# A change to a kernel

A Trainium2 kernel in Tile for eight cores. Each change is traced through the code before it is run; then its result is given, and at the end why.

## The inputs

From the reference program:

~~~python
kernel_name = 'mk_cond_seq_d1_seqx_r4_6c8ee7'
~~~

The reference program's inputs, by name, type and shape, before any split over the cores:

~~~text
x: bfloat16 [32, 256, 288]
cond_1152: bfloat16 [32, 288]
L0_cond_W_qkv: bfloat16 [288, 864]
L0_cond_b_qkv: bfloat16 [864]
L0_cond_W_proj: bfloat16 [288, 288]
L0_cond_b_proj: bfloat16 [288]
L0_cond_W_fc1: bfloat16 [288, 1152]
L0_cond_b_fc1: bfloat16 [1152]
L0_cond_W_fc2: bfloat16 [1152, 288]
L0_cond_b_fc2: bfloat16 [288]
L0_cond_W_ada: bfloat16 [288, 1728]
L0_cond_b_ada: bfloat16 [1728]
~~~

## The kernel

This version passes the check below. Parts that the changes do not touch are left out, as marked.

~~~python
from concourse import mybir
import concourse.bass as bass
from concourse.libnrt import ArmIdentity
from concourse.kernels.custom_comms.operand import get_peer_info
ET = mybir.EngineType
AF = mybir.ActivationFunctionType
ALU = mybir.AluOpType
BF = mybir.dt.bfloat16
F32 = mybir.dt.float32
NB = 4
C = 288
H = 16
D = 18
FF = 1152
NC_ARMS = 128
SHIFT = 40.0
RC_LO, RC_HI = 1e-30, 1e25
PIECES = [(0, 0, 1), (0, 1, 2), (1, 0, 2), (2, 0, 2), (3, 0, 1), (3, 1, 2)]
def input_shard_spec():
    sh = ("core_a", "core_b", "hbm")
    return {"x": (sh, None, None), "cond_1152": (sh, None)}
class Plan:
    LAT = 130
    FILL, COLD = 150, 5100.0
    def __init__(self, fill, busy=None, free=None):
        self.ops, self.fill = [], fill
        self.busy, self.free = dict(busy or {}), list(free or [0.0] * 8)
        self.cold = busy is not None and free is None
    def add(self, eng, dur, fn, deps, rank, take=(), give=()):
        self.ops.append((eng, dur, fn, [d for d in deps if d is not None], rank, take, give))
        return len(self.ops) - 1
    def place(self, take, t):
        free, used, units = self.free, set(), []
        for size in take:
            if size == 2:
                cand = [(max(free[2 * p], free[2 * p + 1]), p, (2 * p, 2 * p + 1)) for p in range(4)
                        if free[2 * p] is not None and free[2 * p + 1] is not None and 2 * p not in used]
            else:
                cand = [(free[k], -k if free[k ^ 1] is None else 8 - k, (k,)) for k in range(8)
                        if free[k] is not None and k not in used]
            if not cand:
                return None
            at, _, banks = min((max(f + self.LAT, t), o, u) for f, o, u in cand)
            t = max(t, at)
            used.update(banks)
            units.append(banks)
        return t, units
    def emit(self):
        ops, n = self.ops, len(self.ops)
# ... lines 50 to 53 left out
                users[d].append(i)
        ready = {i for i in range(n) if not left[i]}
        def start(i):
            eng, _, _, deps, _, take, _ = ops[i]
            t = busy.get(eng, 0.0)
            for d in deps:
                t = max(t, fin[d] + (self.LAT if ops[d][0] != eng else 0 if eng == "PE" else 60))
            return self.place(take, t) if take else (t, [])
        self.fin = fin
        order, done = [], 0
        while done < n:
            best = {}
            for i in ready:
                at = start(i)
                if at is not None:
                    key = (at[0], ops[i][4], i, at[1])
                    if ops[i][0] not in best or key < best[ops[i][0]]:
                        best[ops[i][0]] = key
            t, _, i, got = min(best.values())
            eng, dur, _, _, _, take, give = ops[i]
            if eng == "PE":
                t0 = busy.get(eng, 0.0)
                cold = self.cold and t < self.COLD
                idle = [(f, -k) for k, f in enumerate(free) if f is not None and f + self.LAT <= t0]
                if idle:
                    for _ in range(int((t - t0) / 213 if cold else (t - t0 - 100) / self.FILL)):
                        order.append((t0, len(order), None, -min(idle)[1]))
            done += 1
            fin[i] = busy[eng] = t + dur
            ready.discard(i)
            units[i] = got
# ... lines 85 to 95 left out
        for _, _, i, bank in sorted(order, key=lambda o: o[:2]):
# ... lines 97 to 103 left out
def kernel(tc, ins, outs):
    nc = tc.nc
    x, cond = ins["x"], ins["cond_1152"]
    wqkv_d, bqkv_d = ins["L0_cond_W_qkv"], ins["L0_cond_b_qkv"]
    wproj_d, bproj_d = ins["L0_cond_W_proj"], ins["L0_cond_b_proj"]
    wfc1_d, bfc1_d = ins["L0_cond_W_fc1"], ins["L0_cond_b_fc1"]
# ... lines 110 to 113 left out
    PSUM = bass.MemoryType.PSUM
    with (
        tc.tile_pool(name="const", bufs=1) as cp,
        tc.tile_pool(name="work", bufs=2) as wp,
        tc.tile_pool(name="small", bufs=6) as sp,
        tc.tile_pool(name="dram", bufs=1, space=bass.MemoryType.DRAM) as dp,
        tc.tile_pool(name="psum", bufs=1, space=PSUM) as pp,
    ):
        PS = pp.tile([128, 8, 512], F32, name="PS")
        PB = PS[:].bitcast(BF)
        cin = cp.tile([4, C], BF, name="cin")
        xt = [cp.tile([128, 2, C], BF, name=f"xt{b}") for b in range(NB)]
        wada = cp.tile([97, 3, 6 * C], BF, name="wada")
        wqkv = cp.tile([96, 3, 3 * C], BF, name="wqkv")
        wpad = cp.tile([96, 3, 2, H, 32], BF, name="wpad")
        wproj = cp.tile([97, 3, C], BF, name="wproj")
        wfc1 = cp.tile([128, 3, FF], BF, name="wfc1")
        wfc2 = cp.tile([128, 9, C], BF, name="wfc2")
        brow = cp.tile([1, 2 * C], BF, name="brow")
        browp = cp.tile([1, 2, H, 32], BF, name="browp")
        qkb = cp.tile([128, 4, 2, 1], F32, name="qkb")
        bvb = cp.tile([128, C], BF, name="bvb")
        bf1b = cp.tile([128, 9], BF, name="bf1b")
        bf1 = cp.tile([128, 9], F32, name="bf1")
        bf2 = cp.tile([128, C], BF, name="bf2")
        gb2 = cp.tile([128, NB, C], BF, name="gb2")
        warm = cp.tile([128, 256], BF, name="warm")
        ident = cp.tile([128, 128], BF, name="ident")
        mhalf = cp.tile([128, 2, 1], F32, name="mhalf")
        one = cp.tile([128, 1], F32, name="one")
        oneb = cp.tile([1, 1], BF, name="oneb")
        csT = cp.tile([97, 3, 4], BF, name="csT")
        aone = cp.tile([128, 2, 3, 4], F32, name="aone")
        adaT = cp.tile([128, 4, 3, 4], F32, name="adaT")
        grow = cp.tile([4, 2, C], BF, name="grow")
        gdram = dp.tile([4, 2, C], BF, name="gdram")
        gbc = cp.tile([128, NB, 2, C], BF, name="gbc")
        wpj = cp.tile([97, NB, 3, C], BF, name="wpj")
        hT = [cp.tile([96, 3, 256], BF, name=f"hT{b}") for b in range(NB)]
        h2T = [cp.tile([128, 3, 512], BF, name=f"h2T{p}") for p in range(2)]
        oT = [cp.tile([97, 3, 256], BF, name=f"oT{b}") for b in range(NB)]
        vt = [cp.tile([128, 2, H, D + 1], BF, name=f"vt{b}") for b in range(NB)]
        x2 = [cp.tile([128, 2, C], BF, name=f"x2{b}") for b in range(NB)]
        x2g = [cp.tile([128, 2, C], BF, name=f"x2g{b}") for b in range(NB)]
        mine = [cp.tile([128, 2, C], BF, name=f"mine{b}") for b in range(NB)]
        rcall = cp.tile([128, NB, 2, H, 1], F32, name="rcall")
        every = [cp.tile([128, 7, j1 - j0, C], BF, name=f"every{b}_{j0}") for b, j0, j1 in PIECES]
        q0, q1 = nc.sync, nc.scalar
        def rows(w, p):
            return w.rearrange("(k p) n -> p k n", p=p)
        def load_split(dst, w):
            q0.dma_start(out=dst[:, 0:2, :], in_=rows(w[0:256, :], 128))
            for i in range(4):
                q0.dma_start(out=dst[32 * i:32 * i + 32, 2, :], in_=w[256:288, :])
        q1.dma_start(out=cin[:], in_=cond[:, :])
        q1.dma_start(out=brow[0:1, 0:2 * C], in_=bqkv_d[None, 0:2 * C])
        q0.dma_start(out=xt[0][:], in_=x[0].rearrange("(p j) c -> p j c", j=2))
        q0.dma_start(out=wada[0:96, :, 0:2 * C], in_=rows(wada_d, 96)[:, :, 0:2 * C])
        q0.dma_start(out=wada[96:97, 2, :], in_=bada_d[None, :])
        q0.dma_start(out=wqkv[:], in_=rows(wqkv_d, 96))
        q0.dma_start(out=bvb[:], in_=bqkv_d[2 * C:3 * C].partition_broadcast(128))
        for b in range(1, NB):
            q0.dma_start(out=xt[b][:], in_=x[b].rearrange("(p j) c -> p j c", j=2))
        q0.dma_start(out=wada[0:96, :, 2 * C:6 * C], in_=rows(wada_d, 96)[:, :, 2 * C:6 * C])
        q0.dma_start(out=wproj[0:96, :, :], in_=rows(wproj_d, 96))
        q0.dma_start(out=wproj[96:97, 2, :], in_=bproj_d[None, :])
        q0.dma_start(out=bf2[:], in_=bfc2_d[:].partition_broadcast(128))
        load_split(wfc1, wfc1_d)
        q0.dma_start(out=bf1b[:], in_=bfc1_d.rearrange("(f p) -> p f", p=128))
        q0.dma_start(out=wfc2[:], in_=rows(wfc2_d, 128))
        nc.vector.memset(warm[:], 0.0)
# ... lines 185 to 197 left out
        def kk(k):
            return 97 if k == 2 else 96
# ... lines 200 to 203 left out
        ):
            def fill(bank):
                nc.tensor.matmul(PS[:, bank, 0:256], warm[:, 0:128], warm[:, 0:256], start=True, stop=True)
            def f32(bank, *shape, p=128):
                n = 1
                for k in shape:
                    n *= k
                v = PS[0:p, bank, 0:n]
                if len(shape) == 2:
                    return v.rearrange("p (a b) -> p a b", a=shape[0])
                if len(shape) == 3:
                    return v.rearrange("p (a b c) -> p a b c", a=shape[0], b=shape[1])
                return v
            def b16(bank, a, b, p=128):
                return PB[0:p, bank, 0:a * b].rearrange("p (a b) -> p a b", a=a)
            plan = Plan(fill, {"PE": 700.0})
            def on(eng, dur, fn, deps, rank, take=(), give=()):
                return plan.add(eng, dur, fn, deps, rank, take, give)
            def arrival(t):
                return on(f"dma{t}", t, None, [], 0)
            def ada_pair(slot, v, deps, rank):
                h = {}
                if slot:
                    spans = [(0, 128, 0, 0), (0, 128, 1, 128)] + [(32 * i, 32, 2, 256) for i in range(4)]
                else:
                    spans = [(0, 96, i, 96 * i) for i in range(3)]
                top = 128 if slot else 96
                def mm(banks):
                    h["ps"] = f32(banks[0], 2, 3, 4)
                    for s in range(2):
                        for p0, m, ck, col in spans:
                            for k in range(3):
                                c0 = (v + s) * C + col
                                nc.tensor.matmul(h["ps"][p0:p0 + m, s, ck], wada[0:kk(k), k, c0:c0 + m],
                                                 csT[0:kk(k), k, :], start=k == 0, stop=k == 2)
                a = on("PE", 1000 if slot else 500, mm, deps, rank, [1])
                return on("DVE", 110, lambda: nc.vector.tensor_tensor(
                    adaT[0:top, slot:slot + 2], h["ps"][0:top], aone[0:top], op=ALU.add), [a], rank, give=[(a, 0)])
            def cond_chain(rank):
                h = {}
                def tr(banks):
                    h["ps"] = b16(banks[0], 3, 4, p=96)
                    for k in range(3):
                        nc.tensor.transpose(h["ps"][:, k, :], cin[:, k * 96:(k + 1) * 96], ident[0:4, 0:4])
                def th():
                    h["th"] = sp.tile([96, 3, 4], F32, name="th")
                    nc.scalar.activation(h["th"][:], h["ps"], AF.Tanh, scale=0.5)
                def half():
                    h["half"] = sp.tile([96, 3, 4], F32, name="half")
                    nc.vector.tensor_scalar(h["half"][:], h["ps"], 0.5, None, op0=ALU.mult)
                a = on("PE", 80, tr, [arrival(3600)], rank, [1])
                b = on("ACT", 100, th, [a], rank)
                c = on("DVE", 80, half, [a], rank)
                return on("DVE", 80, lambda: nc.vector.scalar_tensor_tensor(
                    csT[0:96, :, :], h["th"][:], 1.0, h["half"][:], op0=ALU.add, op1=ALU.mult),
                    [b, c], rank, give=[(a, 0)])
            def gates(deps, rank):
                ends = []
                for gi, v in ((0, 2), (1, 5)):
                    h = {}
                    def mm(banks, h=h, v=v):
                        h["ps"] = f32(banks[0], C, p=4)
                        for k in range(3):
                            nc.tensor.matmul(h["ps"], csT[0:kk(k), k, :], wada[0:kk(k), k, v * C:(v + 1) * C],
                                             start=k == 0, stop=k == 2)
                    a = on("PE", 450, mm, deps, rank, [1])
                    ends.append(on("DVE", 365, lambda h=h, gi=gi: nc.vector.tensor_copy(grow[:, gi, :], h["ps"]),
                                   [a], rank, give=[(a, 0)]))
# ... lines 272 to 275 left out
                return on("SP", 5500, bounce, ends, rank)
            def fold(b, deps, rank):
                def f(k):
                    nc.gpsimd.tensor_tensor(wpj[0:kk(k), b, k, :], wproj[0:kk(k), k, :],
                                            gbc[0:kk(k), b, 0, :], op=ALU.mult)
                ops = [on("Pool", 690, lambda k=k: f(k), deps, rank) for k in range(3)]
                on("DVE", 220, lambda: nc.vector.tensor_tensor(gb2[:, b], bf2[:], gbc[:, b, 1, :], op=ALU.mult),
                   deps, b + 3.2)
                return ops
            def stats(h, src, j):
                if j == 0:
                    h["mv"] = sp.tile([128, 2, 2], F32, name="mv")
                    h["st"] = sp.tile([128, 2, 6], F32, name="st")
                nc.vector.bn_stats(h["st"][:, j], src[:, j, :])
                if j == 1:
                    for i in range(2):
                        nc.vector.bn_aggr(h["mv"][:, i], h["st"][:, i])
            def rstd(h):
                h["rs"] = sp.tile([128, 2, 1], F32, name="rs")
                nc.gpsimd.tensor_scalar(h["rs"][:], h["mv"][:, :, 1:2], 1e-6, None, op0=ALU.add)
                nc.gpsimd.tensor_tensor(h["rs"][:], h["rs"][:], mhalf[:], op=ALU.pow)
            def normalize(h, src, on_dve, wide):
                xn = h["xn"] = wp.tile([128, 2, 384], BF, name="xn", bufs=6)
                if not on_dve:
                    nm = sp.tile([128, 2, 1], F32, name="nm")
                    nc.gpsimd.tensor_tensor(nm[:], h["mv"][:, :, 0:1], h["rs"][:], op=ALU.mult)
                    nc.gpsimd.tensor_scalar(nm[:], nm[:], -1.0, None, op0=ALU.mult)
                for j in range(2):
                    if wide:
                        parts = [(xn[:, j, 0:256], src[:, j, 0:256]),
                                 (xn[:, j, 256:384].rearrange("p (r c) -> p r c", r=4),
                                  src[:, j, None, 256:288].to_broadcast([128, 4, 32]))]
                    else:
                        parts = [(xn[:, j, 0:C], src[:, j])]
                    for o, i in parts:
                        if on_dve:
                            nc.vector.tensor_scalar(o, i, h["mv"][:, j, 0:1], h["rs"][:, j],
                                                    op0=ALU.subtract, op1=ALU.mult)
                        else:
                            nc.gpsimd.tensor_scalar(o, i, h["rs"][:, j], nm[:, j], op0=ALU.mult, op1=ALU.add)
            def turn(h, s_sh, bank):
                w = h["w"] = 128 if s_sh else 96
                tp = h["tp"] = b16(bank, 3, 256, p=w)
                for j in range(2):
                    for k in range(3):
                        nc.tensor.transpose(tp[:, k, j * 128:(j + 1) * 128], h["xn"][:, j, k * w:(k + 1) * w], ident[:])
            def modulate(h, dst, k, b, s_sh, eng):
                sh, sc = adaT[0:h["w"], s_sh, k, b:b + 1], adaT[0:h["w"], s_sh + 1, k, b:b + 1]
                if eng == "ACT":
                    nc.scalar.activation(dst[:, k], h["tp"][:, k], AF.Identity, bias=sh, scale=sc)
                else:
                    nc.vector.tensor_scalar(dst[:, k], h["tp"][:, k], sc, sh, op0=ALU.mult, op1=ALU.add)
            def norm_ops(src, deps, rank, on_dve, wide):
                h = {}
                a = on("DVE", 370, lambda: stats(h, src, 0), deps[:1] if wide else deps, rank)
                a = on("DVE", 530, lambda: stats(h, src, 1), [a] + deps, rank)
                a = on("Pool", 850, lambda: rstd(h), [a], rank)
                if on_dve:
                    a = on("DVE", 930 if wide else 560, lambda: normalize(h, src, True, wide), [a], rank)
                else:
                    a = on("Pool", 2000 if wide else 1600, lambda: normalize(h, src, False, wide), [a], rank)
                return h, a
            def turn_ops(h, dst, b, s_sh, deps, ada, rank, engs):
                a = on("PE", 400, lambda banks: turn(h, s_sh, banks[0]), deps, rank, [1])
                return [on(e, 320 if e == "DVE" else 450, lambda k=k, e=e: modulate(h, dst, k, b, s_sh, e),
                           [a, ada], rank, give=[(a, 0)] if k == 2 else ())
                        for k, e in enumerate(engs)]
            def h2view(b):
                return h2T[b // 2][:, :, (b % 2) * 256:(b % 2) * 256 + 256]
            def windows(src):
                return bass.AP(src.tensor, src.offset, [list(src.ap[0]), [C, 2], [D, 8], [1, D]])
            def pad_ops(k, half, eng, deps, rank):
                def f():
                    e = nc.vector if eng == "DVE" else nc.gpsimd
                    c0 = half * 8 * D
                    e.tensor_copy(wpad[:, k, :, 8 * half:8 * half + 8, 0:D], windows(wqkv[:, k, c0:c0 + 32]))
                return on(eng, 210 if eng == "DVE" else 620, f, deps, rank)
            def bias_ops(deps, rank):
                h = {}
                def mm(banks):
                    h["ps"] = f32(banks[0], 4, 2, 1)
                    for g in range(4):
                        for s in range(2):
                            nc.tensor.matmul(h["ps"][:, g, s], browp[0:1, s, 4 * g:4 * g + 4].rearrange(
                                "p h d -> p (h d)"), oneb[:], start=True, stop=True)
                def pad():
                    src = brow[0:1, 0:32]
                    nc.gpsimd.tensor_copy(
                        browp[:, :, :, 0:D],
                        bass.AP(src.tensor, src.offset, [list(src.ap[0]), [C, 2], [D, H], [1, D]]))
                a = on("Pool", 1100, pad, deps, rank)
                a = on("PE", 250, mm, [a], rank, [1])
                return on("DVE", 75, lambda: nc.vector.tensor_copy(qkb[:], h["ps"]), [a], rank, give=[(a, 0)])
            def qk_mm(h, b, g, bank):
                h["ps"] = ps = f32(bank, 2, 256)
                for s in range(2):
                    for k in range(3):
                        nc.tensor.matmul(ps[:, s, :], wpad[:, k, s, 4 * g:4 * g + 4].rearrange("p h d -> p (h d)"),
                                         hT[b][:, k, :], start=k == 0, stop=k == 2)
            def qk_out_act(h, qk, g):
                for s in range(2):
                    nc.scalar.activation(qk[:, g, s], h["ps"][:, s], AF.Identity, bias=qkb[:, g, s])
            def qk_out(h, qk, g):
                nc.vector.tensor_tensor(qk[:, g], h["ps"], qkb[:, g].to_broadcast([128, 2, 256]), op=ALU.add)
            def v_mm(h, b, j, bank):
                h["ps"] = ps = f32(bank, C)
                for k in range(3):
                    nc.tensor.matmul(ps, hT[b][:, k, j * 128:(j + 1) * 128], wqkv[:, k, 2 * C:3 * C],
                                     start=k == 0, stop=k == 2)
            def v_out(h, b, j):
                nc.vector.tensor_tensor(
                    vt[b][:, j, :, 0:D], h["ps"].rearrange("p (h d) -> p h d", h=H),
                    bvb[:].rearrange("p (h d) -> p h d", h=H), op=ALU.add)
            def score_mm(h, qk, g, banks):
                for i in range(2):
                    h[g, i] = PS[:, banks[i]:banks[i] + 2, :].rearrange("p m (t q) -> p m t q", t=2)
                for kt in range(2):
                    for m in range(4):
                        r = 32 * m
                        nc.tensor.matmul(h[g, m // 2][:, m % 2, kt, :], qk[r:r + 32, g, 1, kt * 128:(kt + 1) * 128],
                                         qk[r:r + 32, g, 0, :], start=True, stop=True)
            def score_exp(h, pt, g, i):
                h0 = 4 * g + 2 * i
                nc.scalar.activation(pt[:, h0:h0 + 2], h[g, i], AF.Exp, bias=-SHIFT, scale=D ** -0.5)
            def pv_mm(h, b, j, pt, bank):
                ops = h[j] = f32(bank, H, D + 1)
                for hd in range(H):
# ... lines 403 to 405 left out
            def pv_out(h, b, j, osb):
                nc.vector.tensor_tensor(
                    osb[:, j, :].rearrange("p (h d) -> p h d", h=H), h[j][:, :, 0:D],
                    rcall[:, b, j].to_broadcast([128, H, D]), op=ALU.mult)
            def o_turn(h, osb, bank):
                tp = h["tp"] = b16(bank, 3, 256, p=96)
                for j in range(2):
                    for k in range(3):
                        nc.tensor.transpose(tp[:, k, j * 128:(j + 1) * 128], osb[:, j, k * 96:(k + 1) * 96], ident[:])
            def proj_mm(h, b, j, bank):
                ps = h["pj", j] = f32(bank, C)
                for k in range(3):
# ... lines 418 to 423 left out
            turns = [0]
            def next_bank():
                turns[0] = (turns[0] + 1) % 8
                return turns[0]
            def exact_batch(b):
                h = {}
                qk = wp.tile([128, 4, 2, 256], BF, name="qk")
                for g in range(4):
                    qk_mm(h, b, g, next_bank())
                    qk_out(h, qk, g)
                pt = wp.tile([128, H, 2, 256], BF, name="pt")
                for hd in range(H):
                    r, g = 32 * (hd % 4), hd // 4
                    for j in range(2):
                        ps = f32(next_bank(), 256)
                        nc.tensor.matmul(ps, qk[r:r + 32, g, 0, j * 128:(j + 1) * 128], qk[r:r + 32, g, 1, :],
                                         start=True, stop=True)
                        mx = sp.tile([128, 1], F32, name="mx")
                        nc.vector.tensor_reduce(mx[:], ps, axis=mybir.AxisListType.X, op=ALU.max)
                        nc.vector.tensor_scalar(mx[:], mx[:], -(D ** -0.5), None, op0=ALU.mult)
                        pr = wp.tile([128, 256], BF, name="pr")
                        nc.scalar.activation(pr[:], ps, AF.Exp, bias=mx[:], scale=D ** -0.5)
                        tp = b16(next_bank(), 2, 128)
                        for kt in range(2):
                            nc.tensor.transpose(tp[:, kt, :], pr[:, kt * 128:(kt + 1) * 128], ident[:])
                        nc.vector.tensor_copy(pt[:, hd, :, j * 128:(j + 1) * 128], tp)
                osb = wp.tile([128, 2, C], BF, name="osb", bufs=4)
                for j in range(2):
                    pv_mm(h, b, j, pt, next_bank())
                    nc.vector.reciprocal(rcall[:, b, j], h[j][:, :, D:D + 1])
                    pv_out(h, b, j, osb)
                o_turn(h, osb, next_bank())
                nc.vector.tensor_copy(oT[b][0:96, :, :], h["tp"])
                for j in range(2):
                    proj_mm(h, b, j, next_bank())
                    proj_out(h, b, j)
                    x2g_add(b, j)
                n = {}
                stats(n, x2[b], 0)
                stats(n, x2[b], 1)
                rstd(n)
                normalize(n, x2[b], True, True)
                return n
            gls = [wp.tile([128, 9, 512], BF, name="gl") for _ in range(2)]
            def fc1_mm(h, b0, nb, f0, banks):
                toks = h2T[b0 // 2][:, :, (b0 % 2) * 256:(b0 % 2 + nb) * 256]
                for i in range(3):
                    h[f0 + i] = f32(banks[i], 256 * nb)
                for i in range(3):
                    f = f0 + i
                    for k in range(2):
                        nc.tensor.matmul(h[f], wfc1[:, k, f * 128:(f + 1) * 128], toks[:, k, :],
                                         start=k == 0, stop=False)
                for i in range(3):
                    f = f0 + i
                    r = 32 * i
                    nc.tensor.matmul(h[f], wfc1[r:r + 32, 2, f * 128:(f + 1) * 128], toks[r:r + 32, 2, :],
                                     start=False, stop=True)
            def gelu(h, b0, nb, f):
                nc.scalar.activation(gls[b0 // 2][:, f, (b0 % 2) * 256:(b0 % 2 + nb) * 256], h[f],
                                     AF.Gelu_apprx_tanh, bias=bf1[:, f:f + 1])
            def fc1_ops(b0, nb, deps, rank, first=None):
                h, ends = {}, []
                for f0 in (0, 3, 6):
                    a = on("PE", 2080 if nb == 2 else 1150, lambda banks, f0=f0: fc1_mm(h, b0, nb, f0, banks), deps,
                           rank + f0 * .01, [1, 1, 1])
                    for i in range(3):
                        f = f0 + i
                        ends.append(on("ACT", (572 if nb == 2 else 360) + (1300 if first and f == 0 else 0),
                                       lambda f=f: gelu(h, b0, nb, f), [a] + (first or []), rank + f * .001,
                                       give=[(a, i)]))
                return ends
            def fc2_mm(h, b, j, fs, bank):
                t0 = (b % 2) * 256 + j * 128
                if bank is not None:
# ... lines 499 to 501 left out
            def fc2_out(h, b, j):
                tmp = wp.tile([128, C], BF, name="tmp")
# ... lines 504 to 533 left out
            qks = [wp.tile([128, 4, 2, 256], BF, name="qk") for _ in range(0)]
# ... lines 535 to 539 left out
            pads = [[pad_ops(k, half, "DVE" if half == 0 else "Pool", [wq], -75 + half) for k in range(3)]
                    for half in range(2)]
# ... lines 542 to 544 left out
            gate1 = [None]
            def prepare(b, after):
                if b:
                    norm[b] = norm_ops(xt[b], [arr[b], after], b - 2.2, False, False)
                else:
                    norm[0] = norm_ops(xt[0], [arr[0]], -85, True, False)
                h, a = norm[b]
                turned[b] = turn_ops(h, hT[b], b, 0, [a], ada1, b - 1.4 if b else -78,
                                     ("DVE", "ACT", "DVE") if b == 0 else ("DVE",) * 3)
            prepare(0, None)
            more = {}
            late_by = 1.6
            def attend(b):
                h = {}
                ends = []
                qkh = {}
                def qk_first(h_, g, bank):
                    if "qk" not in qkh:
                        qkh["qk"] = wp.tile([128, 4, 2, 256], BF, name="qk")
                    qk_mm(h_, b, g, bank)
                for g in range(4):
                    hh = {}
                    a = on("PE", 790, lambda banks, hh=hh, g=g: qk_first(hh, g, banks[0]), turned[b] + pads[g // 2],
                           b - 0.95 + 0.25 * g, [1])
                    act = g == 3 or (b == 0 and g == 1)
                    ends.append(on("ACT" if act else "DVE", 720 if act else 605, lambda hh=hh, g=g, act=act: (
                        qk_out_act if act else qk_out)(hh, qkh["qk"], g), [a, biased], b - 0.94 + 0.25 * g,
                        give=[(a, 0)]))
                    if b == 0 and g == 1:
                        gate1[0] = ends[0]
                vds = []
                for j in range(2):
                    hv = {}
                    a = on("PE", 450, lambda banks, hv=hv, j=j: v_mm(hv, b, j, banks[0]), turned[b] + [wq], b + 0.1, [1])
                    vds.append(on("DVE", 370, lambda hv=hv, j=j: v_out(hv, b, j), [a, ones_v[b]], b + 0.11,
                                  give=[(a, 0)]))
                exs, scores = [], []
                def ex_first(g, i):
                    if "pt" not in h:
                        h["pt"] = wp.tile([128, H, 2, 256], BF, name="pt")
                    score_exp(h, h["pt"], g, i)
                for g in range(4):
                    a = on("PE", 480, lambda banks, g=g: score_mm(h, qkh["qk"], g, banks), [ends[g]], b + g * .25 - 100, [2, 2])
                    scores.append(a)
                    for i in range(2):
                        exs.append(on("ACT", 904, lambda g=g, i=i: ex_first(g, i), [a], b + g * .25 + i * .01,
                                      give=[(a, i)]))
                oms = []
                def om_first(j):
                    if "osb" not in h:
                        h["osb"] = wp.tile([128, 2, C], BF, name="osb", bufs=4)
                    pv_out(h, b, j, h["osb"])
# ... lines 597 to 602 left out
                a = on("DVE", 465, lambda: nc.vector.tensor_copy(oT[b][0:96, :, :], h["tp"]), [a, ones_o[b]],
                       b + late_by + .01, give=[(a, 0)])
# ... lines 605 to 612 left out
            bf1c = on("DVE", 70, lambda: nc.vector.tensor_copy(bf1[:], bf1b[:]), [arrival(14000)], 0.9)
            more["fold"] = [fold(b, [gbar], b + 0.5) for b in range(NB)]
            xns2, h2d, allom = [], {}, []
            for b in range(NB):
# ... lines 617 to 619 left out
                    prepare(2, turned[1][0])
                    prepare(3, turned[2][0])
                allom += oms
                h, a = norm_ops(x2[b], ds, b + late_by + .2, b == NB - 1, True)
                xns2.append(h)
                last_norm = a
                if b < 3:
                    h2d[b] = turn_ops(h, h2view(b), b, 2, [a], ada2, b + late_by + .4, ("DVE",) * 3)
            fl = {}
            def flag_vec():
                lim = sp.tile([128, NB * 2 * H], F32, name="lim")
                fl["cnt"] = sp.tile([128, 1], F32, name="cnt")
                rcf = rcall[:].rearrange("p b j h o -> p (b j h o)")
                nc.vector.tensor_scalar(lim[:], rcf, RC_LO, RC_HI, op0=ALU.max, op1=ALU.min)
                nc.vector.scalar_tensor_tensor(lim[:], lim[:], 1.0, rcf, op0=ALU.mult, op1=ALU.not_equal,
                                               accum_out=fl["cnt"][:])
            def flag_sum(banks):
                fl["ps"] = f32(banks[0], 1, p=1)
                nc.tensor.matmul(fl["ps"], fl["cnt"][:], one[:], start=True, stop=True)
            def flag_out():
                fl["flag"] = sp.tile([1, 1], mybir.dt.int32, name="flag")
                nc.vector.tensor_copy(fl["flag"][:], fl["ps"])
# ... lines 642 to 656 left out
                turned3 = turn_ops(norms[3], h2view(3), 3, 2, [earlier(last_norm)], None, -10, ("DVE", "ACT", "DVE"))
# ... lines 658 to 684 left out
~~~

## The check

Each version is built for the chip and then run in the instruction-level simulator with its race detector on. The run must end, and the outputs must be finite and agree with the reference within bounds. A version can fail by a data race, a semaphore race, a deadlock, NaN or inf, wrong values, a read of memory that it has not written, or a refusal by the build. The simulator fills memory that was never written with NaN and refuses most reads of bytes that still belong to an earlier tile. Tile gives a tile its slot at its first write; tiles of one tag take their slots in the order in which the code first writes them, while other ready work may be reordered; a deadlock over slots is found when the kernel is built. The race detector takes semaphore waits and drains, with what follows from them, as order. Queue order serves between TensorE's matmuls and transposes, except in the row-tile case below; on another engine it does not order a compute instruction's write after an earlier compute instruction's read, whatever the distance. It also counts as data races, when nothing orders them, two engines on one PSUM bank and 32-partition quadrant, reads included; two matmuls from different row tiles of one tiling mode into one bank and quadrant; and two Pool instructions in which different Q7 cores both read or both write the same 16 partitions, the cores being counted from each operand's start partition. A wait on an engine's compute instruction covers its earlier compute instructions. Most reads of SBUF or PSUM bytes last written under another tensor's name are refused, padding included.

## Change 1, to the kernel above

~~~diff
--- before.py
+++ after.py
@@ -20,14 +20,14 @@
     sh = ("core_a", "core_b", "hbm")
     return {"x": (sh, None, None), "cond_1152": (sh, None)}
 class Plan:
-    LAT = 130
+    LAT, TURN, STAY = 130, 109, 0.15
     FILL, COLD = 150, 5100.0
     def __init__(self, fill, busy=None, free=None):
         self.ops, self.fill = [], fill
         self.busy, self.free = dict(busy or {}), list(free or [0.0] * 8)
         self.cold = busy is not None and free is None
-    def add(self, eng, dur, fn, deps, rank, take=(), give=()):
-        self.ops.append((eng, dur, fn, [d for d in deps if d is not None], rank, take, give))
+    def add(self, eng, dur, fn, deps, rank, take=(), give=(), mode="ww"):
+        self.ops.append((eng, dur, fn, [d for d in deps if d is not None], rank, take, give, mode))
         return len(self.ops) - 1
     def place(self, take, t):
         free, used, units = self.free, set(), []
@@ -54,23 +54,24 @@
                 users[d].append(i)
         ready = {i for i in range(n) if not left[i]}
         def start(i):
-            eng, _, _, deps, _, take, _ = ops[i]
+            eng, _, _, deps, _, take = ops[i][:6]
             t = busy.get(eng, 0.0)
             for d in deps:
                 t = max(t, fin[d] + (self.LAT if ops[d][0] != eng else 0 if eng == "PE" else 60))
             return self.place(take, t) if take else (t, [])
         self.fin = fin
-        order, done = [], 0
+        order, done, now = [], 0, "w"
         while done < n:
             best = {}
             for i in ready:
                 at = start(i)
                 if at is not None:
-                    key = (at[0], ops[i][4], i, at[1])
+                    turns = ops[i][0] == "PE" and ops[i][7][0] != now
+                    key = (at[0], ops[i][4] + turns * self.STAY, i, at[1])
                     if ops[i][0] not in best or key < best[ops[i][0]]:
                         best[ops[i][0]] = key
             t, _, i, got = min(best.values())
-            eng, dur, _, _, _, take, give = ops[i]
+            eng, dur, _, _, _, take, give, mode = ops[i]
             if eng == "PE":
                 t0 = busy.get(eng, 0.0)
                 cold = self.cold and t < self.COLD
@@ -78,6 +79,8 @@
                 if idle:
                     for _ in range(int((t - t0) / 213 if cold else (t - t0 - 100) / self.FILL)):
                         order.append((t0, len(order), None, -min(idle)[1]))
+                dur += (mode[0] != now) * self.TURN
+                now = mode[1]
             done += 1
             fin[i] = busy[eng] = t + dur
             ready.discard(i)
@@ -124,8 +127,8 @@
         cin = cp.tile([4, C], BF, name="cin")
         xt = [cp.tile([128, 2, C], BF, name=f"xt{b}") for b in range(NB)]
         wada = cp.tile([97, 3, 6 * C], BF, name="wada")
-        wqkv = cp.tile([96, 3, 3 * C], BF, name="wqkv")
-        wpad = cp.tile([96, 3, 2, H, 32], BF, name="wpad")
+        wqkv = cp.tile([128, 3, 3 * C], BF, name="wqkv")
+        wpad = cp.tile([128, 3, 2, H, 32], BF, name="wpad")
         wproj = cp.tile([97, 3, C], BF, name="wproj")
         wfc1 = cp.tile([128, 3, FF], BF, name="wfc1")
         wfc2 = cp.tile([128, 9, C], BF, name="wfc2")
@@ -149,7 +152,7 @@
         gdram = dp.tile([4, 2, C], BF, name="gdram")
         gbc = cp.tile([128, NB, 2, C], BF, name="gbc")
         wpj = cp.tile([97, NB, 3, C], BF, name="wpj")
-        hT = [cp.tile([96, 3, 256], BF, name=f"hT{b}") for b in range(NB)]
+        hT = [cp.tile([128, 3, 256], BF, name=f"hT{b}") for b in range(NB)]
         h2T = [cp.tile([128, 3, 512], BF, name=f"h2T{p}") for p in range(2)]
         oT = [cp.tile([97, 3, 256], BF, name=f"oT{b}") for b in range(NB)]
         vt = [cp.tile([128, 2, H, D + 1], BF, name=f"vt{b}") for b in range(NB)]
@@ -161,16 +164,16 @@
         q0, q1 = nc.sync, nc.scalar
         def rows(w, p):
             return w.rearrange("(k p) n -> p k n", p=p)
-        def load_split(dst, w):
+        def load_split(dst, w, copies):
             q0.dma_start(out=dst[:, 0:2, :], in_=rows(w[0:256, :], 128))
-            for i in range(4):
+            for i in range(copies):
                 q0.dma_start(out=dst[32 * i:32 * i + 32, 2, :], in_=w[256:288, :])
         q1.dma_start(out=cin[:], in_=cond[:, :])
         q1.dma_start(out=brow[0:1, 0:2 * C], in_=bqkv_d[None, 0:2 * C])
         q0.dma_start(out=xt[0][:], in_=x[0].rearrange("(p j) c -> p j c", j=2))
         q0.dma_start(out=wada[0:96, :, 0:2 * C], in_=rows(wada_d, 96)[:, :, 0:2 * C])
         q0.dma_start(out=wada[96:97, 2, :], in_=bada_d[None, :])
-        q0.dma_start(out=wqkv[:], in_=rows(wqkv_d, 96))
+        load_split(wqkv, wqkv_d, 2)
         q0.dma_start(out=bvb[:], in_=bqkv_d[2 * C:3 * C].partition_broadcast(128))
         for b in range(1, NB):
             q0.dma_start(out=xt[b][:], in_=x[b].rearrange("(p j) c -> p j c", j=2))
@@ -178,7 +181,7 @@
         q0.dma_start(out=wproj[0:96, :, :], in_=rows(wproj_d, 96))
         q0.dma_start(out=wproj[96:97, 2, :], in_=bproj_d[None, :])
         q0.dma_start(out=bf2[:], in_=bfc2_d[:].partition_broadcast(128))
-        load_split(wfc1, wfc1_d)
+        load_split(wfc1, wfc1_d, 4)
         q0.dma_start(out=bf1b[:], in_=bfc1_d.rearrange("(f p) -> p f", p=128))
         q0.dma_start(out=wfc2[:], in_=rows(wfc2_d, 128))
         nc.vector.memset(warm[:], 0.0)
@@ -217,17 +220,13 @@
             def b16(bank, a, b, p=128):
                 return PB[0:p, bank, 0:a * b].rearrange("p (a b) -> p a b", a=a)
             plan = Plan(fill, {"PE": 700.0})
-            def on(eng, dur, fn, deps, rank, take=(), give=()):
-                return plan.add(eng, dur, fn, deps, rank, take, give)
+            def on(eng, dur, fn, deps, rank, take=(), give=(), mode="ww"):
+                return plan.add(eng, dur, fn, deps, rank, take, give, mode)
             def arrival(t):
                 return on(f"dma{t}", t, None, [], 0)
             def ada_pair(slot, v, deps, rank):
                 h = {}
-                if slot:
-                    spans = [(0, 128, 0, 0), (0, 128, 1, 128)] + [(32 * i, 32, 2, 256) for i in range(4)]
-                else:
-                    spans = [(0, 96, i, 96 * i) for i in range(3)]
-                top = 128 if slot else 96
+                spans = [(0, 128, 0, 0), (0, 128, 1, 128)] + [(32 * i, 32, 2, 256) for i in range(4 if slot else 2)]
                 def mm(banks):
                     h["ps"] = f32(banks[0], 2, 3, 4)
                     for s in range(2):
@@ -236,9 +235,9 @@
                                 c0 = (v + s) * C + col
                                 nc.tensor.matmul(h["ps"][p0:p0 + m, s, ck], wada[0:kk(k), k, c0:c0 + m],
                                                  csT[0:kk(k), k, :], start=k == 0, stop=k == 2)
-                a = on("PE", 1000 if slot else 500, mm, deps, rank, [1])
+                a = on("PE", 1000 if slot else 660, mm, deps, rank, [1])
                 return on("DVE", 110, lambda: nc.vector.tensor_tensor(
-                    adaT[0:top, slot:slot + 2], h["ps"][0:top], aone[0:top], op=ALU.add), [a], rank, give=[(a, 0)])
+                    adaT[:, slot:slot + 2], h["ps"], aone[:], op=ALU.add), [a], rank, give=[(a, 0)])
             def cond_chain(rank):
                 h = {}
                 def tr(banks):
@@ -294,19 +293,17 @@
                 h["rs"] = sp.tile([128, 2, 1], F32, name="rs")
                 nc.gpsimd.tensor_scalar(h["rs"][:], h["mv"][:, :, 1:2], 1e-6, None, op0=ALU.add)
                 nc.gpsimd.tensor_tensor(h["rs"][:], h["rs"][:], mhalf[:], op=ALU.pow)
-            def normalize(h, src, on_dve, wide):
+            def normalize(h, src, on_dve, copies):
+                h["copies"] = copies
                 xn = h["xn"] = wp.tile([128, 2, 384], BF, name="xn", bufs=6)
                 if not on_dve:
                     nm = sp.tile([128, 2, 1], F32, name="nm")
                     nc.gpsimd.tensor_tensor(nm[:], h["mv"][:, :, 0:1], h["rs"][:], op=ALU.mult)
                     nc.gpsimd.tensor_scalar(nm[:], nm[:], -1.0, None, op0=ALU.mult)
                 for j in range(2):
-                    if wide:
-                        parts = [(xn[:, j, 0:256], src[:, j, 0:256]),
-                                 (xn[:, j, 256:384].rearrange("p (r c) -> p r c", r=4),
-                                  src[:, j, None, 256:288].to_broadcast([128, 4, 32]))]
-                    else:
-                        parts = [(xn[:, j, 0:C], src[:, j])]
+                    parts = [(xn[:, j, 0:256], src[:, j, 0:256]),
+                             (xn[:, j, 256:256 + 32 * copies].rearrange("p (r c) -> p r c", r=copies),
+                              src[:, j, None, 256:288].to_broadcast([128, copies, 32]))]
                     for o, i in parts:
                         if on_dve:
                             nc.vector.tensor_scalar(o, i, h["mv"][:, j, 0:1], h["rs"][:, j],
@@ -314,26 +311,28 @@
                         else:
                             nc.gpsimd.tensor_scalar(o, i, h["rs"][:, j], nm[:, j], op0=ALU.mult, op1=ALU.add)
             def turn(h, s_sh, bank):
-                w = h["w"] = 128 if s_sh else 96
-                tp = h["tp"] = b16(bank, 3, 256, p=w)
+                h["tp"] = b16(bank, 3, 256)
                 for j in range(2):
                     for k in range(3):
-                        nc.tensor.transpose(tp[:, k, j * 128:(j + 1) * 128], h["xn"][:, j, k * w:(k + 1) * w], ident[:])
+                        w = 32 * h["copies"] if k == 2 else 128
+                        nc.tensor.transpose(h["tp"][0:w, k, j * 128:(j + 1) * 128],
+                                            h["xn"][:, j, k * 128:k * 128 + w], ident[:])
             def modulate(h, dst, k, b, s_sh, eng):
-                sh, sc = adaT[0:h["w"], s_sh, k, b:b + 1], adaT[0:h["w"], s_sh + 1, k, b:b + 1]
+                w = 32 * h["copies"] if k == 2 else 128
+                sh, sc = adaT[0:w, s_sh, k, b:b + 1], adaT[0:w, s_sh + 1, k, b:b + 1]
                 if eng == "ACT":
-                    nc.scalar.activation(dst[:, k], h["tp"][:, k], AF.Identity, bias=sh, scale=sc)
+                    nc.scalar.activation(dst[0:w, k], h["tp"][0:w, k], AF.Identity, bias=sh, scale=sc)
                 else:
-                    nc.vector.tensor_scalar(dst[:, k], h["tp"][:, k], sc, sh, op0=ALU.mult, op1=ALU.add)
-            def norm_ops(src, deps, rank, on_dve, wide):
+                    nc.vector.tensor_scalar(dst[0:w, k], h["tp"][0:w, k], sc, sh, op0=ALU.mult, op1=ALU.add)
+            def norm_ops(src, deps, rank, on_dve, copies):
                 h = {}
-                a = on("DVE", 370, lambda: stats(h, src, 0), deps[:1] if wide else deps, rank)
+                a = on("DVE", 370, lambda: stats(h, src, 0), deps[:1] if copies == 4 else deps, rank)
                 a = on("DVE", 530, lambda: stats(h, src, 1), [a] + deps, rank)
                 a = on("Pool", 850, lambda: rstd(h), [a], rank)
                 if on_dve:
-                    a = on("DVE", 930 if wide else 560, lambda: normalize(h, src, True, wide), [a], rank)
+                    a = on("DVE", 930, lambda: normalize(h, src, True, copies), [a], rank)
                 else:
-                    a = on("Pool", 2000 if wide else 1600, lambda: normalize(h, src, False, wide), [a], rank)
+                    a = on("Pool", 2000, lambda: normalize(h, src, False, copies), [a], rank)
                 return h, a
             def turn_ops(h, dst, b, s_sh, deps, ada, rank, engs):
                 a = on("PE", 400, lambda banks: turn(h, s_sh, banks[0]), deps, rank, [1])
@@ -366,25 +365,40 @@
                 a = on("Pool", 1100, pad, deps, rank)
                 a = on("PE", 250, mm, [a], rank, [1])
                 return on("DVE", 75, lambda: nc.vector.tensor_copy(qkb[:], h["ps"]), [a], rank, give=[(a, 0)])
-            def qk_mm(h, b, g, bank):
-                h["ps"] = ps = f32(bank, 2, 256)
+            def qk_mm(h, b, g0, bank):
                 for s in range(2):
-                    for k in range(3):
-                        nc.tensor.matmul(ps[:, s, :], wpad[:, k, s, 4 * g:4 * g + 4].rearrange("p h d -> p (h d)"),
-                                         hT[b][:, k, :], start=k == 0, stop=k == 2)
+                    for i in range(2):
+                        ps, g = h[g0 + i, s] = PS[:, bank + s, 256 * i:256 * i + 256], g0 + i
+                        for k in range(2):
+                            nc.tensor.matmul(ps, wpad[:, k, s, 4 * g:4 * g + 4].rearrange("p h d -> p (h d)"),
+                                             hT[b][:, k, :], start=k == 0, stop=False)
+                for i in range(2):
+                    h[g0 + i] = PS[:, bank:bank + 2, 256 * i:256 * i + 256]
+            def qk_rest(h, b, g0):
+                for g in (g0, g0 + 1):
+                    for s in range(2):
+                        r = 32 * s
+                        nc.tensor.matmul(h[g, s][0], wpad[r:r + 32, 2, s, 4 * g:4 * g + 4].rearrange("p h d -> p (h d)"),
+                                         hT[b][r:r + 32, 2, :], start=False, stop=True)
             def qk_out_act(h, qk, g):
                 for s in range(2):
-                    nc.scalar.activation(qk[:, g, s], h["ps"][:, s], AF.Identity, bias=qkb[:, g, s])
+                    nc.scalar.activation(qk[:, g, s], h[g][:, s], AF.Identity, bias=qkb[:, g, s])
             def qk_out(h, qk, g):
-                nc.vector.tensor_tensor(qk[:, g], h["ps"], qkb[:, g].to_broadcast([128, 2, 256]), op=ALU.add)
-            def v_mm(h, b, j, bank):
-                h["ps"] = ps = f32(bank, C)
-                for k in range(3):
-                    nc.tensor.matmul(ps, hT[b][:, k, j * 128:(j + 1) * 128], wqkv[:, k, 2 * C:3 * C],
-                                     start=k == 0, stop=k == 2)
+                nc.vector.tensor_tensor(qk[:, g], h[g], qkb[:, g].to_broadcast([128, 2, 256]), op=ALU.add)
+            def v_mm(h, b, banks):
+                for j in range(2):
+                    h["v", j] = f32(banks[j], C)
+                    for k in range(2):
+                        nc.tensor.matmul(h["v", j], hT[b][:, k, j * 128:(j + 1) * 128], wqkv[:, k, 2 * C:3 * C],
+                                         start=k == 0, stop=False)
+            def v_rest(h, b):
+                for j in range(2):
+                    r = 32 * j
+                    nc.tensor.matmul(h["v", j], hT[b][r:r + 32, 2, j * 128:(j + 1) * 128],
+                                     wqkv[r:r + 32, 2, 2 * C:3 * C], start=False, stop=True)
             def v_out(h, b, j):
                 nc.vector.tensor_tensor(
-                    vt[b][:, j, :, 0:D], h["ps"].rearrange("p (h d) -> p h d", h=H),
+                    vt[b][:, j, :, 0:D], h["v", j].rearrange("p (h d) -> p h d", h=H),
                     bvb[:].rearrange("p (h d) -> p h d", h=H), op=ALU.add)
             def score_mm(h, qk, g, banks):
                 for i in range(2):
@@ -425,12 +439,18 @@
             def next_bank():
                 turns[0] = (turns[0] + 1) % 8
                 return turns[0]
+            def next_pair():
+                turns[0] = (turns[0] | 1) + 2
+                return (turns[0] - 1) % 8
             def exact_batch(b):
                 h = {}
                 qk = wp.tile([128, 4, 2, 256], BF, name="qk")
-                for g in range(4):
-                    qk_mm(h, b, g, next_bank())
-                    qk_out(h, qk, g)
+                for g0 in (0, 2):
+                    bank = next_pair()
+                    qk_mm(h, b, g0, bank)
+                    qk_rest(h, b, g0)
+                    for g in (g0, g0 + 1):
+                        qk_out(h, qk, g)
                 pt = wp.tile([128, H, 2, 256], BF, name="pt")
                 for hd in range(H):
                     r, g = 32 * (hd % 4), hd // 4
@@ -462,7 +482,7 @@
                 stats(n, x2[b], 0)
                 stats(n, x2[b], 1)
                 rstd(n)
-                normalize(n, x2[b], True, True)
+                normalize(n, x2[b], True, 4)
                 return n
             gls = [wp.tile([128, 9, 512], BF, name="gl") for _ in range(2)]
             def fc1_mm(h, b0, nb, f0, banks):
@@ -485,8 +505,8 @@
             def fc1_ops(b0, nb, deps, rank, first=None):
                 h, ends = {}, []
                 for f0 in (0, 3, 6):
-                    a = on("PE", 2080 if nb == 2 else 1150, lambda banks, f0=f0: fc1_mm(h, b0, nb, f0, banks), deps,
-                           rank + f0 * .01, [1, 1, 1])
+                    a = on("PE", 1940 if nb == 2 else 1030, lambda banks, f0=f0: fc1_mm(h, b0, nb, f0, banks), deps,
+                           rank + f0 * .01, [1, 1, 1], mode="wt")
                     for i in range(3):
                         f = f0 + i
                         ends.append(on("ACT", (572 if nb == 2 else 360) + (1300 if first and f == 0 else 0),
@@ -545,50 +565,52 @@
             gate1 = [None]
             def prepare(b, after):
                 if b:
-                    norm[b] = norm_ops(xt[b], [arr[b], after], b - 2.2, False, False)
+                    norm[b] = norm_ops(xt[b], [arr[b], after], b - 2.2, False, 2)
                 else:
-                    norm[0] = norm_ops(xt[0], [arr[0]], -85, True, False)
+                    norm[0] = norm_ops(xt[0], [arr[0]], -85, True, 2)
                 h, a = norm[b]
                 turned[b] = turn_ops(h, hT[b], b, 0, [a], ada1, b - 1.4 if b else -78,
                                      ("DVE", "ACT", "DVE") if b == 0 else ("DVE",) * 3)
             prepare(0, None)
-            more = {}
+            more, scored = {}, {}
             late_by = 1.6
             def attend(b):
                 h = {}
                 ends = []
                 qkh = {}
-                def qk_first(h_, g, bank):
+                def qk_first(h_, g, act):
                     if "qk" not in qkh:
                         qkh["qk"] = wp.tile([128, 4, 2, 256], BF, name="qk")
-                    qk_mm(h_, b, g, bank)
+                    (qk_out_act if act else qk_out)(h_, qkh["qk"], g)
                 for g in range(4):
-                    hh = {}
-                    a = on("PE", 790, lambda banks, hh=hh, g=g: qk_first(hh, g, banks[0]), turned[b] + pads[g // 2],
-                           b - 0.95 + 0.25 * g, [1])
+                    if g % 2 == 0:
+                        hh = {}
+                        a = on("PE", 1050, lambda banks, hh=hh, g=g: qk_mm(hh, b, g, banks[0]),
+                               turned[b] + pads[g // 2], b - 0.95 + 0.25 * g, [2])
+                        c = on("PE", 262, lambda hh=hh, g=g: qk_rest(hh, b, g), [a], b - 0.94 + 0.25 * g, mode="tt")
                     act = g == 3 or (b == 0 and g == 1)
-                    ends.append(on("ACT" if act else "DVE", 720 if act else 605, lambda hh=hh, g=g, act=act: (
-                        qk_out_act if act else qk_out)(hh, qkh["qk"], g), [a, biased], b - 0.94 + 0.25 * g,
-                        give=[(a, 0)]))
+                    ends.append(on("ACT" if act else "DVE", 720 if act else 605, lambda hh=hh, g=g, act=act: qk_first(hh, g, act),
+                        [c, biased] + ends[g - 1:g] * (g % 2) + scored.get(b - 2, []), b - 0.94 + 0.25 * g, give=[(a, 0)] if g % 2 else ()))
                     if b == 0 and g == 1:
                         gate1[0] = ends[0]
                 vds = []
-                for j in range(2):
-                    hv = {}
-                    a = on("PE", 450, lambda banks, hv=hv, j=j: v_mm(hv, b, j, banks[0]), turned[b] + [wq], b + 0.1, [1])
-                    vds.append(on("DVE", 370, lambda hv=hv, j=j: v_out(hv, b, j), [a, ones_v[b]], b + 0.11,
-                                  give=[(a, 0)]))
+                a = on("PE", 600, lambda banks: v_mm(h, b, banks), turned[b] + [wq], b + 0.1, [1, 1])
+                c = on("PE", 148, lambda: v_rest(h, b), [a], b + 0.1, mode="tt")
+                for j in range(2):
+                    vds.append(on("DVE", 370, lambda j=j: v_out(h, b, j), [c, ones_v[b]], b + 0.11, give=[(a, j)]))
                 exs, scores = [], []
                 def ex_first(g, i):
                     if "pt" not in h:
                         h["pt"] = wp.tile([128, H, 2, 256], BF, name="pt")
                     score_exp(h, h["pt"], g, i)
                 for g in range(4):
-                    a = on("PE", 480, lambda banks, g=g: score_mm(h, qkh["qk"], g, banks), [ends[g]], b + g * .25 - 100, [2, 2])
+                    a = on("PE", 262, lambda banks, g=g: score_mm(h, qkh["qk"], g, banks), [ends[g]],
+                           b + g * .25 - 100, [2, 2], mode="tt")
                     scores.append(a)
                     for i in range(2):
                         exs.append(on("ACT", 904, lambda g=g, i=i: ex_first(g, i), [a], b + g * .25 + i * .01,
                                       give=[(a, i)]))
+                scored[b] = scores
                 oms = []
                 def om_first(j):
                     if "osb" not in h:
@@ -620,7 +642,7 @@
                     prepare(2, turned[1][0])
                     prepare(3, turned[2][0])
                 allom += oms
-                h, a = norm_ops(x2[b], ds, b + late_by + .2, b == NB - 1, True)
+                h, a = norm_ops(x2[b], ds, b + late_by + .2, b == NB - 1, 4)
                 xns2.append(h)
                 last_norm = a
                 if b < 3:
~~~

### Trace

1. The hunks, in order.
- Plan: `TURN`, `STAY` and a `mode` field per op; they alter PE order and estimated times.
- `wqkv`, `wpad` and `hT` grow from 96 to 128 partitions.
- `load_split` takes `copies`: 2 for wqkv, 4 for wfc1.
- `ada_pair`: slot 0 uses 128+128+32-row spans with two copies; the add covers all 128 partitions.
- `normalize`, `turn`, `modulate`, `norm_ops`: `wide` becomes `copies`; chunk 2 has width 32*copies.
- `qk_mm`/`qk_rest`: a pair of groups over two banks, with the last 32 channels in row tiles.
- `v_mm`/`v_rest`: two banks, the same split.
- `next_pair` and `exact_batch` follow the new qk form.
- `fc1_ops`: durations and mode.
- `attend`: qk ops per pair, the `wp.tile` call of `qk` moved to the output op, `scored` dependencies.

2. Plan unpacking. Ops are now eight-tuples. `start` uses `ops[i][:6]` for six names, and `eng, dur, _, _, _, take, give, mode` takes eight. The sort key stays four long, so `t, _, i, got` fits. The lines of `emit` left out cannot be checked. Nothing fails in what is printed.

3. Does `load_split(wqkv, wqkv_d, 2)` cover what is read? Chunks 0 and 1 get rows 0..255 on 128 partitions. Chunk 2 gets rows 256..287 on partitions 0-31 and again on 32-63; partitions 64-127 of chunk 2 get nothing there. `pad_ops` still copies `windows(wqkv[:, k, c0:c0 + 32])` into `wpad[:, k, ...]` over all 128 partitions, k=2 included. Unless one of the left-out set-up lines writes those rows, the copy picks up the NaN fill in partitions 64-127. Where does it go? `qk_rest` reads only `wpad[r:r + 32, 2, ...]` with r = 0 or 32, `qk_mm` reads k = 0 and 1, and `v_rest` reads `wqkv[r:r + 32, 2, ...]`, r = 0 or 32. The NaN reaches no matmul. The read itself stays a recorded doubt, since the check names reads of unwritten memory.

4. `ada_pair`, slot 0: chunk 2 is written at partitions 0-31 and 32-63, while the add reads `h["ps"]` on 128 partitions. Partitions 64-127 of columns ck=2 hold whatever the bank held. `fill` writes all 128 partitions of columns 0..255. With every bank free at 0.0, `min(idle)` gives (0.0, -7), bank 7; a single unit also prefers bank 7 (o = 8-7 = 1). So zeros from `fill` are plausible there, though the left-out lines decide. The resulting adaT rows are unused, as `modulate` takes `adaT[0:w, ...]` with w = 64 for k=2. No value reaches the output.

5. Norm and transpose with copies=2. xn columns 0..255 and 256..319 are written. `turn` reads k=0: 0..127, k=1: 128..255, k=2: 256..319 (w=64). tp rows 0:64 of chunk 2 are written and read by `modulate`, which writes `dst[0:64, 2]`. hT chunk 2 is then read only at rows 0-31 and 32-63. For copies=4, w=128 and columns 256..383 are covered. This closes on `w = 32 * h["copies"] if k == 2 else 128`.

6. `qk_rest`, row tiles. The chained assignment stores the pair `(PS slice, g0 + i)`, so `h[g, s][0]` is the PSUM slice. s=0 uses rows 0-31 into bank; s=1 uses rows 32-63 into bank+1. Different row tiles therefore meet different banks. In `v_rest`, j=0 uses rows 0-31 into banks[0], j=1 rows 32-63 into banks[1]. No row-tile collision.

7. Accumulation bits in `qk_mm`. Take g0=0, banks 6 and 7, s=0.
- i=0, k=0: `start=k == 0` is True into bank 6, columns 0..255: bits of the whole bank clear, then columns 0..255 set.
- i=0, k=1: start=False, columns 0..255 accumulate; chunks 0+1 are summed.
- i=1, k=0: start=True into bank 6, columns 256..511.
The Trainium skill's PSUM page states that such a matmul clears the written bits of the whole 2 KiB bank on the quadrants it writes, not only of its own columns; 512 fp32 columns are exactly that bank. So bits of columns 0..255 become clear while their data stay.
- i=1, k=1: columns 256..511 accumulate.
s=1 repeats this in bank 7.

8. Does something close the first group before that clear? The old `qk_mm` ran all three k of one half before the other half's start, so nothing was left to add. Here the third part is in `qk_rest`, planned after all of `qk_mm` through `[a]`. Its g=0, s=0 matmul uses start=False into bank 6, columns 0..255, whose bits are clear: it overwrites. The slice ends up holding only channels 256..287. g=1 finds its bits set and adds correctly. For g0=2 the same happens: group 2 loses 256 of 288 channels, group 3 is right. Both s (q and k) lose them, in every batch.

9. Effect downstream. Groups 0 and 2 are heads 0-3 and 8-11. Their q and k are 32-channel remnants plus bias, so half the heads get different softmax weights. Values remain finite: scores are smaller and `SHIFT` is 40, so sums stay around e^-40 times 256, about 1e-15, inside `RC_LO`..`RC_HI` after reciprocal. The flag therefore need not trigger; if it does, `exact_batch` calls the same `qk_mm` and `qk_rest` and repeats the fault. The outputs pick up wrong attention through proj and the residual.

10. `v_mm`: each j has its own bank, one start per bank, and `v_rest` adds to set bits. Sound.

11. `attend`, readers of the shared banks. `qk_out` for g=0 is on DVE; for b=0, g=1 is on ACT, reading the same banks. `ends[g - 1:g] * (g % 2)` makes odd g depend on its even partner, and the banks are released only by the odd one. Readers depend on `c`, after `qk_rest`. No bank race.

12. The `qk` tag has bufs=2. Its first write is in `qk_first`, which now also calls `wp.tile`; `scored.get(b - 2, [])` places batch 2's first write after batch 0's score matmuls. The slot order b=0,1,2,3 does not form a cycle in the printed lines.

13. `next_pair`: turns 0 gives 0|1+2 = 3, pair 2,3; then 5, pair 4,5; later 9 returns 0, pair 0,1. Even starts, in range.

14. Weighing. The overwrite in step 8 happens on every schedule and corrupts half the heads. The wide copy in step 3 is the rival: it touches unwritten rows earlier, yet its bytes reach no result, and the simulator's stated answer to such memory is a NaN fill. The forecast is finite outputs that disagree with the reference, with the unwritten read as the second possibility.

Verdict before the run: it gives wrong values (chance of passing: 6 in 100).

### Result

The version read memory that it had not written, or went out of bounds.

~~~text
concourse.bass_interp.WorkerFailure: Worker process crashed during simulation: 1 (exit code 1), 2 (exit code 1), 3 (exit code 1), 4 (exit code 1), 5 (exit code 1), 6 (exit code 1), 7 (exit code 1), 8 (exit code 1)
Worker 1 raised RuntimeError: Attempt to read data for sbuf tensor wqkv_115 (id: 12) accessed memory that's partially uninitialized
(The other workers' errors are in this exception's `raised`, and on stderr.)
~~~

## Trying a fix

Step 3 holds: worker 1's message names `wqkv_115` (id 12), whose chunk 2 lacks partitions 64-127, which the copy in `pad_ops` reads. That copy must stop at 64. Steps 7-8 need mending too: the second `start` per bank; the slot 0 add's range of step 4 is narrowed as well, as a precaution.

~~~diff
--- before.py
+++ after.py
@@ -237,6 +237,9 @@
                                                  csT[0:kk(k), k, :], start=k == 0, stop=k == 2)
                 a = on("PE", 1000 if slot else 660, mm, deps, rank, [1])
-                return on("DVE", 110, lambda: nc.vector.tensor_tensor(
-                    adaT[:, slot:slot + 2], h["ps"], aone[:], op=ALU.add), [a], rank, give=[(a, 0)])
+                def plus():
+                    w = 128 if slot else 64
+                    nc.vector.tensor_tensor(adaT[:, slot:slot + 2, 0:2], h["ps"][:, :, 0:2], aone[:, :, 0:2], op=ALU.add)
+                    nc.vector.tensor_tensor(adaT[0:w, slot:slot + 2, 2], h["ps"][0:w, :, 2], aone[0:w, :, 2], op=ALU.add)
+                return on("DVE", 110, plus, [a], rank, give=[(a, 0)])
             def cond_chain(rank):
                 h = {}
@@ -348,5 +351,6 @@
                     e = nc.vector if eng == "DVE" else nc.gpsimd
                     c0 = half * 8 * D
-                    e.tensor_copy(wpad[:, k, :, 8 * half:8 * half + 8, 0:D], windows(wqkv[:, k, c0:c0 + 32]))
+                    w = 64 if k == 2 else 128
+                    e.tensor_copy(wpad[0:w, k, :, 8 * half:8 * half + 8, 0:D], windows(wqkv[0:w, k, c0:c0 + 32]))
                 return on(eng, 210 if eng == "DVE" else 620, f, deps, rank)
             def bias_ops(deps, rank):
@@ -372,5 +376,5 @@
                         for k in range(2):
                             nc.tensor.matmul(ps, wpad[:, k, s, 4 * g:4 * g + 4].rearrange("p h d -> p (h d)"),
-                                             hT[b][:, k, :], start=k == 0, stop=False)
+                                             hT[b][:, k, :], start=i == 0 and k == 0, stop=False)
                 for i in range(2):
                     h[g0 + i] = PS[:, bank:bank + 2, 256 * i:256 * i + 256]
~~~

Chunk 2 is now copied only where `load_split` wrote it, and `qk_rest` reads nothing beyond partition 63. The slot 0 add reads only matmul outputs. One `start` per bank leaves both groups' bits usable, provided the `i == 0` matmul stays first in the queue. Remaining risks are that order and the left-out set-up of `wpad`. Passing is more likely than not. Chance of passing: 77 in 100.

The patched version stopped with an error in the simulator.

~~~text
concourse.bass_interp.WorkerFailure: Worker process crashed during simulation: 1 (exit code 1), 2 (exit code 1), 3 (exit code 1), 4 (exit code 1), 5 (exit code 1), 6 (exit code 1), 7 (exit code 1), 8 (exit code 1)
Worker 1 raised RuntimeError: I-334: start=False matmul into PS_108 outside an open accumulation group in that PSUM bank (none started, already stopped, or the data belongs to another group): missing start=True?
(The other workers' errors are in this exception's `raised`, and on stderr.)
~~~

### A second try, on top of the first

The first fault is gone: no unwritten read is reported, and another that it hid shows. The first try's bit repair fell short. Worker 1's I-334 refuses a `start=False` matmul into `PS_108` outside the bank's open accumulation group. With `start=i == 0 and k == 0`, the `i == 1` half of each bank, columns 256-511, had no start of its own. Moreover `qk_rest` stopped `g0` before it added to `g0 + 1` in the same bank. The fault goes back to the change's split, which keeps two groups open per bank. A repair must finish one group, `stop=True` included, before the next `start=True`. Closing `g0` inside `qk_mm` does that; four banks per pair would also serve, but would alter the bank plan, which has built.

~~~diff
--- before.py
+++ after.py
@@ -371,18 +371,19 @@
                 return on("DVE", 75, lambda: nc.vector.tensor_copy(qkb[:], h["ps"]), [a], rank, give=[(a, 0)])
             def qk_mm(h, b, g0, bank):
-                for s in range(2):
-                    for i in range(2):
+                for i in range(2):
+                    for s in range(2):
                         ps, g = h[g0 + i, s] = PS[:, bank + s, 256 * i:256 * i + 256], g0 + i
                         for k in range(2):
                             nc.tensor.matmul(ps, wpad[:, k, s, 4 * g:4 * g + 4].rearrange("p h d -> p (h d)"),
-                                             hT[b][:, k, :], start=i == 0 and k == 0, stop=False)
+                                             hT[b][:, k, :], start=k == 0, stop=False)
+                    if i == 0:
+                        qk_rest(h, b, g0)
                 for i in range(2):
                     h[g0 + i] = PS[:, bank:bank + 2, 256 * i:256 * i + 256]
-            def qk_rest(h, b, g0):
-                for g in (g0, g0 + 1):
-                    for s in range(2):
-                        r = 32 * s
-                        nc.tensor.matmul(h[g, s][0], wpad[r:r + 32, 2, s, 4 * g:4 * g + 4].rearrange("p h d -> p (h d)"),
-                                         hT[b][r:r + 32, 2, :], start=False, stop=True)
+            def qk_rest(h, b, g):
+                for s in range(2):
+                    r = 32 * s
+                    nc.tensor.matmul(h[g, s][0], wpad[r:r + 32, 2, s, 4 * g:4 * g + 4].rearrange("p h d -> p (h d)"),
+                                     hT[b][r:r + 32, 2, :], start=False, stop=True)
             def qk_out_act(h, qk, g):
                 for s in range(2):
@@ -453,5 +454,5 @@
                     bank = next_pair()
                     qk_mm(h, b, g0, bank)
-                    qk_rest(h, b, g0)
+                    qk_rest(h, b, g0 + 1)
                     for g in (g0, g0 + 1):
                         qk_out(h, qk, g)
@@ -592,5 +593,5 @@
                         a = on("PE", 1050, lambda banks, hh=hh, g=g: qk_mm(hh, b, g, banks[0]),
                                turned[b] + pads[g // 2], b - 0.95 + 0.25 * g, [2])
-                        c = on("PE", 262, lambda hh=hh, g=g: qk_rest(hh, b, g), [a], b - 0.94 + 0.25 * g, mode="tt")
+                        c = on("PE", 262, lambda hh=hh, g=g: qk_rest(hh, b, g + 1), [a], b - 0.94 + 0.25 * g, mode="tt")
                     act = g == 3 or (b == 0 and g == 1)
                     ends.append(on("ACT" if act else "DVE", 720 if act else 605, lambda hh=hh, g=g, act=act: qk_first(hh, g, act),
~~~

Each bank now holds one open group at a time: the second start clears only bits of a sum already finished. The last channels stay in row tiles, s=0 and s=1 in different banks, and the plan's ops and bank counts are unchanged. The new risk is a full-height matmul following a row-tile one in the same bank; they are of different tiling modes. A later hidden fault remains possible, but passing is likely. Chance of passing: 83 in 100.

The patched version passed the check.

The run confirms a cure for the check; not run on a chip. "A repair must finish one group" is too strong: by the written bits, one start as the first matmul of each bank serves both groups. By those bits "had no start of its own" is no fault either. I-334 does not name the matmul, so whether the simulator refused the `i == 1` matmul or the one after `g0`'s stop is not settled by the message. Against the first try, the second only meets the simulator's rule; by the written bits both leave the same sums. The patch gives up batching both groups' row tiles. The op planned at 1050 now issues ten matmuls instead of eight, the one at 262 two instead of four, and `"ww"` leaves out the change to row tiles and back inside `qk_mm`.

## Why change 1 failed

The deciding rule is the check's: a copy that reads SBUF memory which the version has not written fails, whatever becomes of the bytes. Before the change, `rows(wqkv_d, 96)` filled every partition of every chunk of a 96-partition tile, so a whole-tile copy was safe.

The second fault has two sides. By the Trainium skill's page on PSUM, a second `start` clears the bank's written bits, and a later `start=False` matmul then overwrites an unfinished sum. The first try removed that clear and met the simulator's own rule, as the message puts it: a `start=False` matmul is refused outside an open accumulation group in that PSUM bank (none started, already stopped, or the data belongs to another group). The likely breach is that `qk_rest` had stopped `g0` before adding to `g0 + 1`, but the message would also fit the missing start of `g0 + 1`. The same page gives `last_mm` no observable effect, and a matmul onto clear bits overwrites, so either objection is the checker's alone. The old `qk_mm` finished all three k of one half before starting the next, which met both rules.

On a chip. Only the checker objects to the unwritten read; by the code and the pages no harm to the result on a chip follows from it (not run).

The trace in hindsight. Step 3 had the right lines and the right partitions, then demoted them: "The NaN reaches no matmul. The read itself stays a recorded doubt". It noted that the check names such reads, and still weighed this one by whether its bytes reach an output. Step 14 repeated the error by calling the NaN fill the simulator's answer, although this read stops the run. The copy also precedes the `qk_mm` that depends on `pads`.

Steps 7 and 8 stand by the Trainium skill's page on PSUM: the second `start` clears the bits, and `qk_rest` overwrites groups 0 and 2. The wrong values themselves were not run. The patched version closes `g0` before that second start. The first try shows that one start per bank was not enough for the simulator while `qk_rest` kept `stop=True` on both groups.

Step 4's bank argument was a guess about bank choice. No message named that add, so its split is a precaution.

To carry over. When a load is narrowed to fewer partitions of a tile, compare every remaining reader's partition range with what is written, whole-tile copies included. Under this check most unwritten reads fail even if no result uses the bytes. When two sums share a PSUM bank, check where each starts and stops in issue order.
